# A change to a kernel

A Trainium2 kernel in Tile for eight cores. Each change is traced through the code before it is run; then its result is given, and at the end why.

## The inputs

From the reference program:

~~~python
kernel_name = 'mk_seq_preln_d1_jaxref_r4_a9ee1f'
~~~

The reference program's inputs, by name, type and shape, before any split over the cores:

~~~text
L0_attn_x: bfloat16 [2, 4096, 256]
L0_attn_Wq: bfloat16 [256, 256]
L0_attn_Wk: bfloat16 [256, 256]
L0_attn_Wv: bfloat16 [256, 256]
L0_attn_Wo: bfloat16 [256, 256]
L0_attn_lambda_q1: bfloat16 [16]
L0_attn_lambda_k1: bfloat16 [16]
L0_attn_lambda_q2: bfloat16 [16]
L0_attn_lambda_k2: bfloat16 [16]
L0_attn_ln_w: bfloat16 [32]
L0_attn_ln_b: bfloat16 [32]
L0_ffn_w_gate: bfloat16 [256, 8]
L0_ffn_c_fc: bfloat16 [8, 256, 768]
L0_ffn_c_proj: bfloat16 [8, 384, 256]
~~~

## The kernel

This version passes the check below. Lines that stand in the diff are not repeated here, as marked.

~~~python
import math
import numpy as np
import concourse.bass as bass
import concourse.tile as tile
from concourse import mybir
F32 = mybir.dt.float32
F16 = mybir.dt.float16
BF16 = mybir.dt.bfloat16
U32 = mybir.dt.uint32
ALU = mybir.AluOpType
ACTF = mybir.ActivationFunctionType
AX = mybir.AxisListType
P = 128
NT = 4
TOK = NT * P
E = 8
# ... lines 17 to 23 stand in the diff
def input_shard_spec():
    return {}
def kernel(tc, ins, outs):
    nc = tc.nc
    out = outs[0]
    x = ins["L0_attn_x"]
    const_np = np.zeros((P, P + 8), np.float32)
    const_np[:, 0:P] = np.eye(P)
    const_np[:, P:P + 8] = np.arange(8)[None, :]
    const_dram = nc.inline_tensor(const_np, name="constants")
    sel_np = np.zeros((8, 8, P), np.float16)
    for r in range(8):
        sel_np[r, :r, :] = 1.0
    sel_dram = nc.inline_tensor(sel_np.reshape(64, P), name="rank_select")
    smap_np = np.zeros((P, 8, 64), np.float16)
    for b in range(4):
        for c2 in range(2):
# ... lines 41 to 51 stand in the diff
    with contextlib.ExitStack() as st:
        cp = st.enter_context(tc.tile_pool(name="const", bufs=1))
        sb = st.enter_context(tc.tile_pool(name="work", bufs=1))
        ps = st.enter_context(tc.tile_pool(name="psum", bufs=1, space=bass.MemoryType.PSUM))
        def pst(shape, dt, tag, bufs):
# ... lines 57 to 63 stand in the diff
        nc.sync.dma_start(out=x_all[:, 0], in_=xf[bass.ds(pid * P, P), 0:NT, :])
        for i in (1, 0, 2):
            nc.scalar.dma_start(out=wqkv[:, :, i, :], in_=wq_src[i])
        nc.sync.dma_start(out=x_all[:, 1], in_=xf[bass.ds(pid * P, P), NT:2 * NT, :])
        lams = cp.tile([P, 4, 16], BF16, name="lams")
        for i, nm in enumerate(("lambda_q1", "lambda_k1", "lambda_q2", "lambda_k2")):
            nc.scalar.dma_start(out=lams[:, i, :], in_=ins["L0_attn_" + nm].rearrange("(o d) -> o d", o=1).broadcast_to([P, 16]))
        consts = cp.tile([P, P + 8], F32, name="consts")
        nc.scalar.dma_start(out=consts[:], in_=const_dram[:, :])
        wo = cp.tile([P, 2, D], BF16, name="wo")
        nc.scalar.dma_start(out=wo[:], in_=ins["L0_attn_Wo"].rearrange("(c p) f -> p c f", p=P))
        lnw32 = cp.tile([32, 2], BF16, name="lnw32")
        nc.scalar.dma_start(out=lnw32[:, 0:1], in_=ins["L0_attn_ln_w"].rearrange("(d o) -> d o", o=1))
        nc.scalar.dma_start(out=lnw32[:, 1:2], in_=ins["L0_attn_ln_b"].rearrange("(d o) -> d o", o=1))
        wg = cp.tile([P, 2, E], BF16, name="wg")
        nc.scalar.dma_start(out=wg[:], in_=ins["L0_ffn_w_gate"].rearrange("(c p) f -> p c f", p=P))
        sel = cp.tile([8, P], F16, name="sel")
        nc.sync.dma_start(out=sel[:], in_=sel_dram[bass.ds(pid * 8, 8), :])
        cfc = cp.tile([P, E, 2, 2 * F], BF16, name="cfc")
        cpj = cp.tile([P, E, 3, D], BF16, name="cpj")
        def load_expert(e):
            nc.sync.dma_start(out=cfc[:, e], in_=ins["L0_ffn_c_fc"][e].rearrange("(c p) f -> p c f", p=P))
            nc.sync.dma_start(out=cpj[:, e], in_=ins["L0_ffn_c_proj"][e].rearrange("(c p) f -> p c f", p=P))
        ident32 = consts[:, 0:P]
        iota8 = consts[:, P:P + 8]
# ... lines 89 to 113 stand in the diff
            rep = ident[0:32, 0:32].unsqueeze(1).broadcast_to([32, 4, 32])
            lrep = cp.tile([32, 4, 32], BF16, name="lrep")
            nc.gpsimd.tensor_copy(lrep[:], rep)
            nc.tensor.matmul(lw_ps[:, 0:2], lrep[:].rearrange("p a b -> p (a b)"), lnw32[:], start=True, stop=True)
            nc.scalar.copy(lnw[:], lw_ps[:, 0:2])
            lnws = cp.tile([P, 1], F32, name="lnws")
            nc.scalar.activation(lnws[:], lw_ps[:, 0:1], ACTF.Copy, scale=1.0 - LINIT)
# ... lines 121 to 264 stand in the diff
                nc.vector.max(out=top[:, j, :], in_=lg[:, j, :])
                nc.vector.max_index(out=idx[:, j, :], in_max=top[:, j, :], in_values=lg[:, j, :])
            idf = sb.tile([P, NT, 2], F32, tag="idf", name="idf", bufs=1)
            nc.vector.tensor_copy(idf[:], idx[:, :, 0:2])
            oh = sb.tile([P, NT, 2, E], F32, tag="oh", name="oh", bufs=1)
# ... lines 270 to 297 stand in the diff
            z = sb.tile([P, NT], F32, tag="z", name="z", bufs=1)
            nc.vector.tensor_reduce(out=z[:], in_=ld[:], op=ALU.add, axis=AX.X)
            nc.vector.reciprocal(z[:], z[:])
            wk = sb.tile([P, NT, 2], F32, tag="wk", name="wk", bufs=1)
            nc.vector.tensor_tensor(out=wk[:], in0=ld[:, :, 0:2], in1=z[:].unsqueeze(2).broadcast_to([P, NT, 2]), op=ALU.mult)
# ... lines 303 to 433 stand in the diff
~~~

## The check

Each version is built for the chip and then run in the instruction-level simulator with its race detector on. The run must end, and the outputs must be finite and agree with the reference within bounds. A version can fail by a data race, a semaphore race, a deadlock, NaN or inf, wrong values, a read of memory that it has not written, or a refusal by the build. The simulator fills memory that was never written with NaN and refuses most reads of bytes that still belong to an earlier tile. Tile gives a tile its slot at its first write; tiles of one tag take their slots in the order in which the code first writes them, while other ready work may be reordered; a deadlock over slots is found when the kernel is built.

## Change 1, to the kernel above

~~~diff
--- before.py
+++ after.py
@@ -17,7 +17,6 @@
 D = 256
 F = 384
 CAP = 1024.0
-CA = 192
 CB = 64
 LINIT = 0.8 - 0.6 * math.exp(-0.3 * 12)
 GROUPS = [list(range(8))]
@@ -41,11 +40,11 @@
             for p in range(P):
                 n, hh = p // 32, (p % 32) // 16
                 smap_np[p, b * 2 + c2, (n * 2 + hh) * 8 + (4 * c2 + n + b) % 8] = 1.0
-    half_np = np.zeros((P, 4 * P + CA), np.float16)
+    half_np = np.zeros((P, 4 * P + CB), np.float16)
     half_np[:, 0:P] = np.eye(P)
     half_np[:, P:2 * P] = np.triu(np.ones((P, P)), 1)
     half_np[:, 2 * P:3 * P] = 1.0
-    half_np[:, 4 * P:] = np.arange(1, CA + 1)[None, :]
+    half_np[:, 4 * P:] = np.arange(1, CB + 1)[None, :]
     half_dram = nc.inline_tensor(np.concatenate([half_np, smap_np.reshape(P, 512)], axis=1), name="half_constants")
     pid = nc.sync.partition_id()
     import contextlib
@@ -57,7 +56,7 @@
             return ps.tile(shape, dt, tag=tag, name=tag, bufs=bufs)
         x_all = cp.tile([P, 2, NT, D], BF16, name="x_all")
         xf = x.rearrange("b (j t) d -> t (b j) d", t=1024)
-        hc = cp.tile([P, 4 * P + CA + 512], F16, name="hc")
+        hc = cp.tile([P, 4 * P + CB + 512], F16, name="hc")
         wqkv = cp.tile([P, 2, 3, D], BF16, name="wqkv")
         wq_src = [ins[nm].rearrange("(c p) f -> p c f", p=P) for nm in ("L0_attn_Wq", "L0_attn_Wk", "L0_attn_Wv")]
         nc.scalar.dma_start(out=hc[:], in_=half_dram[:, :])
@@ -89,25 +88,28 @@
         ident = hc[:, 0:P]
         upper = hc[:, P:2 * P]
         ones = hc[:, 2 * P:3 * P]
-        iota1 = hc[:, 4 * P:4 * P + CA]
-        smap = hc[:, 4 * P + CA:].rearrange("p (u k) -> p u k", u=8)
+        iota1 = hc[:, 4 * P:4 * P + CB]
+        smap = hc[:, 4 * P + CB:].rearrange("p (u k) -> p u k", u=8)
         neghalf = cp.tile([P, NT * 8], F32, name="neghalf")
         nc.gpsimd.memset(neghalf[:], -0.5)
         wvp = cp.tile([P, 2, D], BF16, name="wvp")
         nc.gpsimd.tensor_copy(wvp[:].rearrange("p c (e m) -> p c e m", m=8), wqkv[:, :, 2, :].rearrange("p c (m e) -> p c e m", m=8))
+        identb = cp.tile([P, P], BF16, name="identb")
+        nc.gpsimd.tensor_copy(identb[:], ident)
         wg32 = cp.tile([P, 2, E], F32, name="wg32")
         nc.gpsimd.tensor_copy(wg32[:], wg[:])
-        lp = cp.tile([P, 2, 16], F32, name="lp")
-        nc.vector.tensor_tensor(out=lp[:], in0=lams[:, 0:4:2, :], in1=lams[:, 1:4:2, :], op=ALU.mult)
-        ls = cp.tile([P, 2], F32, name="ls")
-        nc.vector.tensor_reduce(out=ls[:], in_=lp[:], op=ALU.add, axis=AX.X)
-        le = cp.tile([P, 2], F32, name="le")
-        nc.scalar.activation(le[:], ls[:], ACTF.Exp)
+        wos = cp.tile([P, 2, D], F16, name="wos")
+        cb = cp.tile([1, D], F16, name="cb")
         neglam = cp.tile([P, 1], F32, name="neglam")
-        nc.vector.tensor_tensor(out=neglam[:], in0=le[:, 1:2], in1=le[:, 0:1], op=ALU.subtract)
-        nc.vector.tensor_scalar(out=neglam[:], in0=neglam[:], scalar1=-LINIT, scalar2=None, op0=ALU.add)
-        wos = cp.tile([P, 2, D], F16, name="wos")
-        cb = cp.tile([P, D], F32, name="cb")
+        def prep_lambda():
+            lp = cp.tile([P, 2, 16], F32, name="lp")
+            nc.vector.tensor_tensor(out=lp[:], in0=lams[:, 0:4:2, :], in1=lams[:, 1:4:2, :], op=ALU.mult)
+            ls = cp.tile([P, 2], F32, name="ls")
+            nc.vector.tensor_reduce(out=ls[:], in_=lp[:], op=ALU.add, axis=AX.X)
+            le = cp.tile([P, 2], F32, name="le")
+            nc.scalar.activation(le[:], ls[:], ACTF.Exp)
+            nc.vector.tensor_tensor(out=neglam[:], in0=le[:, 1:2], in1=le[:, 0:1], op=ALU.subtract)
+            nc.vector.tensor_scalar(out=neglam[:], in0=neglam[:], scalar1=-LINIT, scalar2=None, op0=ALU.add)
         def prep_wo():
             lnw = cp.tile([P, 2], BF16, name="lnw")
             lw_ps = pst([P, 512], F32, "rot", 3)
@@ -121,144 +123,160 @@
             nc.gpsimd.tensor_scalar(out=wos[:], in0=wo[:], scalar1=lnws[:], scalar2=None, op0=ALU.mult)
             cb_ps = pst([P, 512], F32, "rot", 3)
             for c in range(2):
-                nc.tensor.matmul(cb_ps[:, 0:D], lnw[:, 1:2].broadcast_to([P, P]), wo[:, c, :], start=(c == 0), stop=(c == 1))
-            nc.scalar.activation(cb[:], cb_ps[:, 0:D], ACTF.Copy, scale=1.0 - LINIT)
-        def layernorm_stats(src, tag):
-            st6 = sb.tile([P, NT, 6], F32, tag="st6" + tag, name="st6" + tag, bufs=2)
-            mv = sb.tile([P, NT, 2], F32, tag="mv" + tag, name="mv" + tag, bufs=2)
-            for j in range(NT):
+                nc.tensor.matmul(cb_ps[0:1, 0:D], lnw[:, 1:2], wo[:, c, :], start=(c == 0), stop=(c == 1))
+            nc.scalar.activation(cb[:], cb_ps[0:1, 0:D], ACTF.Copy, scale=1.0 - LINIT)
+        def rsqrt(dst, src, scale, eps, n):
+            if scale is None:
+                nc.gpsimd.tensor_scalar(out=dst, in0=src, scalar1=eps, scalar2=None, op0=ALU.add)
+            else:
+                nc.gpsimd.tensor_scalar(out=dst, in0=src, scalar1=scale, scalar2=eps, op0=ALU.mult, op1=ALU.add)
+            nc.gpsimd.tensor_tensor(out=dst, in0=dst, in1=neghalf[:, 0:n], op=ALU.pow)
+        GT = 2
+        GP = GT * P
+        def stats(src, tag):
+            st6 = sb.tile([P, GT, 6], F32, tag="st6" + tag, name="st6" + tag, bufs=2)
+            mv = sb.tile([P, GT, 2], F32, tag="mv" + tag, name="mv" + tag, bufs=2)
+            for j in range(GT):
                 nc.vector.bn_stats(st6[:, j, :], src[:, j, :])
                 nc.vector.bn_aggr(mv[:, j, :], st6[:, j, :])
-            rstd = sb.tile([P, NT], F32, tag="rstd" + tag, name="rstd" + tag, bufs=2)
-            nc.vector.tensor_scalar(out=rstd[:], in0=mv[:, :, 1], scalar1=1e-5, scalar2=None, op0=ALU.add)
-            nc.gpsimd.tensor_tensor(out=rstd[:], in0=rstd[:], in1=neghalf[:, 0:NT], op=ALU.pow)
+            rstd = sb.tile([P, GT], F32, tag="rstd" + tag, name="rstd" + tag, bufs=2)
+            rsqrt(rstd[:], mv[:, :, 1], None, 1e-5, GT)
             return mv, rstd
-        def attention(hf, S):
-            xs = x_all[:, hf]
-            mv, rstd = layernorm_stats(xs, "1")
-            xn = sb.tile([P, NT, D], F16, tag="xn", name="xn", bufs=2)
-            for j in range(NT):
+        class Half:
+            pass
+        halves = [Half(), Half()]
+        for hf, H in enumerate(halves):
+            H.x1 = cp.tile([P, NT, D], F32, name="x1_%d" % hf)
+            H.x2b = cp.tile([P, NT, D], F16, name="x2b_%d" % hf)
+            H.lg = cp.tile([P, NT, E], F32, name="lg_%d" % hf)
+        def attention(hf, gi):
+            H = halves[hf]
+            sl = slice(gi * GT, (gi + 1) * GT)
+            xs = x_all[:, hf, sl]
+            mv, rstd = stats(xs, "1")
+            yield
+            xn = sb.tile([P, GT, D], F16, tag="xn", name="xn", bufs=2)
+            for j in range(GT):
                 nc.vector.tensor_scalar(out=xn[:, j, :], in0=xs[:, j, :], scalar1=mv[:, j, 0:1], scalar2=rstd[:, j:j + 1],
                                         op0=ALU.subtract, op1=ALU.mult)
-            xt_ps = pst([P, 2, TOK], F16, "rot", 3)
-            for j in range(NT):
+            xt_ps = pst([P, 2, GP], F16, "rot", 3)
+            for j in range(GT):
                 for c in range(2):
                     nc.tensor.transpose(xt_ps[:, c, j * P:(j + 1) * P], xn[:, j, c * P:(c + 1) * P], ident)
-            xnT = sb.tile([P, 2, TOK], F16, tag="xnT", name="xnT", bufs=2)
+            xnT = sb.tile([P, 2, GP], F16, tag="xnT", name="xnT", bufs=2)
             nc.scalar.copy(xnT[:], xt_ps[:])
             yield
-            qT = sb.tile([P, 2, TOK], F16, tag="qT", name="qT", bufs=2)
-            kr = sb.tile([P, 4, 2, TOK], F16, tag="kr", name="kr", bufs=2)
-            vt = sb.tile([P, NT, 32, 8], F16, tag="vt", name="vt", bufs=2)
+            qT = sb.tile([P, 2, GP], F16, tag="qT", name="qT", bufs=2)
+            kr = sb.tile([P, 4, 2, GP], F16, tag="kr", name="kr", bufs=2)
+            vt = sb.tile([P, GT, 32, 8], F16, tag="vt", name="vt", bufs=2)
             for i, dst in ((1, kr[:, 0]), (0, qT[:])):
-                for c in range(2):
-                    pq = pst([P, TOK], F32, "rot", 3)
+                pq = pst([P, 2, GP], F32, "rot", 3)
+                for c in range(2):
                     for kc in range(2):
-                        nc.tensor.matmul(pq[:], wqkv[:, kc, i, c * P:(c + 1) * P], xnT[:, kc, :], start=(kc == 0), stop=(kc == 1))
-                    nc.scalar.copy(dst[:, c, :], pq[:])
+                        nc.tensor.matmul(pq[:, c, :], wqkv[:, kc, i, c * P:(c + 1) * P], xnT[:, kc, :], start=(kc == 0), stop=(kc == 1))
+                nc.scalar.copy(dst, pq[:])
                 if i == 1:
                     for b in range(1, 4):
                         n = P - 32 * b
                         nc.sync.dma_start(out=kr[0:n, b], in_=kr[32 * b:P, 0])
                         for c in range(2):
                             nc.sync.dma_start(out=kr[n:P, b, c], in_=kr[0:32 * b, 0, 1 - c])
-            yield
-            for jj in range(2):
-                pv = pst([P, 2, D], F32, "rot", 3)
-                for j in range(2):
-                    for kc in range(2):
-                        nc.tensor.matmul(pv[:, j, :], xnT[:, kc, (2 * jj + j) * P:(2 * jj + j + 1) * P], wvp[:, kc, :], start=(kc == 0), stop=(kc == 1))
-                nc.scalar.copy(vt[:, 2 * jj:2 * jj + 2].rearrange("p j e m -> p j (e m)"), pv[:])
-            sc = pst([P, NT, 2, 64], F32, "sc", 1)
+                yield
+            pv = pst([P, GT, D], F32, "rot", 3)
+            for j in range(GT):
+                for kc in range(2):
+                    nc.tensor.matmul(pv[:, j, :], xnT[:, kc, j * P:(j + 1) * P], wvp[:, kc, :], start=(kc == 0), stop=(kc == 1))
+            nc.scalar.copy(vt[:].rearrange("p j e m -> p j (e m)"), pv[:])
+            yield
+            sc = pst([P, GT, 2, 64], F32, "sc", 1)
             for b in range(4):
-                pr = sb.tile([P, 2, 2, TOK], F16, tag="pr", name="pr", bufs=2)
-                nc.vector.tensor_tensor(out=pr[:], in0=qT[:].unsqueeze(2).broadcast_to([P, 2, 2, TOK]),
-                                        in1=kr[:, b].unsqueeze(1).broadcast_to([P, 2, 2, TOK]), op=ALU.mult)
+                pr = sb.tile([P, 2, 2, GP], F16, tag="pr", name="pr", bufs=3)
+                nc.vector.tensor_tensor(out=pr[:], in0=qT[:].unsqueeze(2).broadcast_to([P, 2, 2, GP]),
+                                        in1=kr[:, b].unsqueeze(1).broadcast_to([P, 2, 2, GP]), op=ALU.mult)
                 for c in range(2):
                     for c2 in range(2):
-                        for j in range(NT):
+                        for j in range(GT):
                             nc.tensor.matmul(sc[:, j, c, :], pr[:, c, c2, j * P:(j + 1) * P], smap[:, b * 2 + c2, :],
                                              start=(b == 0 and c == 0 and c2 == 0 and j == 0), stop=(b == 3 and c2 == 1),
                                              skip_group_check=True)
                 yield
-            mx = sb.tile([P, NT * 16], F32, tag="mx", name="mx", bufs=2)
+            R = GT * 16
+            mx = sb.tile([P, R], F32, tag="mx", name="mx", bufs=2)
             scv = sc[:].rearrange("p j c (n m) -> p (j c n) m", m=8)
             nc.vector.tensor_reduce(out=mx[:], in_=scv, op=ALU.max, axis=AX.X)
-            sub = sb.tile([P, NT * 16, 8], F32, tag="sub", name="sub", bufs=1)
-            nc.vector.tensor_tensor(out=sub[:], in0=scv, in1=mx[:].unsqueeze(2).broadcast_to([P, NT * 16, 8]), op=ALU.subtract)
-            ex = sb.tile([P, NT * 16, 8], F16, tag="ex", name="ex", bufs=2)
+            sub = sb.tile([P, R, 8], F32, tag="sub", name="sub", bufs=2)
+            nc.vector.tensor_tensor(out=sub[:], in0=scv, in1=mx[:].unsqueeze(2).broadcast_to([P, R, 8]), op=ALU.subtract)
+            ex = sb.tile([P, R, 8], F16, tag="ex", name="ex", bufs=2)
             nc.scalar.activation(ex[:], sub[:], ACTF.Exp, scale=0.5)
             yield
-            sm = sb.tile([P, NT * 8, 2], F32, tag="sm", name="sm", bufs=2)
+            sm = sb.tile([P, R // 2, 2], F32, tag="sm", name="sm", bufs=2)
             nc.vector.tensor_reduce(out=sm[:].rearrange("p a h -> p (a h)"), in_=ex[:], op=ALU.add, axis=AX.X)
-            rs = sb.tile([P, NT * 8, 2], F32, tag="rs", name="rs", bufs=2)
+            rs = sb.tile([P, R // 2, 2], F32, tag="rs", name="rs", bufs=2)
             nc.vector.reciprocal(rs[:], sm[:])
             nc.vector.tensor_scalar(out=rs[:, :, 1], in0=rs[:, :, 1], scalar1=neglam[:], scalar2=None, op0=ALU.mult)
-            pw = sb.tile([P, NT * 16, 8], F32, tag="pw", name="pw", bufs=1)
-            nc.vector.tensor_tensor(out=pw[:], in0=ex[:], in1=rs[:].rearrange("p a h -> p (a h)").unsqueeze(2).broadcast_to([P, NT * 16, 8]), op=ALU.mult)
-            pm = sb.tile([P, NT, 8, 8], F16, tag="pm", name="pm", bufs=2)
+            pw = sb.tile([P, R, 8], F32, tag="pw", name="pw", bufs=2)
+            nc.vector.tensor_tensor(out=pw[:], in0=ex[:], in1=rs[:].rearrange("p a h -> p (a h)").unsqueeze(2).broadcast_to([P, R, 8]), op=ALU.mult)
+            pm = sb.tile([P, GT, 8, 8], F16, tag="pm", name="pm", bufs=2)
             pwv = pw[:].rearrange("p (a h) u -> p a h u", h=2)
             nc.vector.tensor_tensor(out=pm[:].rearrange("p j n m -> p (j n) m"), in0=pwv[:, :, 0, :], in1=pwv[:, :, 1, :], op=ALU.add)
-            at = sb.tile([P, NT, D], F32, tag="at", name="at", bufs=1)
-            for j in range(NT):
-                yield
-                eng = nc.gpsimd if j == NT - 1 else nc.vector
-                av = sb.tile([P, 8, 32, 8], F16, tag="av%d" % (j == NT - 1), name="av", bufs=1 + (j < NT - 1))
-                eng.tensor_tensor(out=av[:], in0=pm[:, j].unsqueeze(2).broadcast_to([P, 8, 32, 8]),
-                                  in1=vt[:, j].unsqueeze(1).broadcast_to([P, 8, 32, 8]), op=ALU.mult)
-                a1 = sb.tile([P, D, 4], F16, tag="a1%d" % (j == NT - 1), name="a1", bufs=1)
+            yield
+            at = pst([P, GT, D], F32, "at", 1)
+            for j in range(GT):
+                av = sb.tile([P, 8, 32, 8], F16, tag="av", name="av", bufs=3)
+                nc.vector.tensor_tensor(out=av[:], in0=pm[:, j].unsqueeze(2).broadcast_to([P, 8, 32, 8]),
+                                        in1=vt[:, j].unsqueeze(1).broadcast_to([P, 8, 32, 8]), op=ALU.mult)
                 avv = av[:].rearrange("p n e m -> p (n e) m")
-                eng.tensor_tensor(out=a1[:], in0=avv[:, :, 0:4], in1=avv[:, :, 4:8], op=ALU.add)
-                a2 = sb.tile([P, D, 2], F16, tag="a2%d" % (j == NT - 1), name="a2", bufs=1)
-                eng.tensor_tensor(out=a2[:], in0=a1[:, :, 0:2], in1=a1[:, :, 2:4], op=ALU.add)
-                eng.tensor_tensor(out=at[:, j, :], in0=a2[:, :, 0], in1=a2[:, :, 1], op=ALU.add)
-            yield
-            sq = sb.tile([P, NT, D], F32, tag="big", name="sq", bufs=2)
+                for m in range(8):
+                    nc.tensor.matmul(at[:, j, :], ident, avv[:, :, m], start=(m == 0), stop=(m == 7))
+                yield
+            sq = sb.tile([P, GT, D], F32, tag="sq", name="sq", bufs=2)
             nc.scalar.activation(sq[:], at[:], ACTF.Square)
-            ss = sb.tile([P, NT * 8], F32, tag="ss", name="ss", bufs=2)
+            ss = sb.tile([P, GT * 8], F32, tag="ss", name="ss", bufs=2)
             nc.vector.tensor_reduce(out=ss[:], in_=sq[:].rearrange("p j (n e) -> p (j n) e", e=32), op=ALU.add, axis=AX.X)
-            nc.vector.tensor_scalar(out=ss[:], in0=ss[:], scalar1=1.0 / 32.0, scalar2=1e-8, op0=ALU.mult, op1=ALU.add)
-            nc.gpsimd.tensor_tensor(out=ss[:], in0=ss[:], in1=neghalf[:], op=ALU.pow)
-            an = sb.tile([P, NT, D], F16, tag="an", name="an", bufs=1)
+            rsqrt(ss[:], ss[:], 1.0 / 32.0, 1e-8, GT * 8)
+            yield
+            an = sb.tile([P, GT, D], F16, tag="an", name="an", bufs=2)
             nc.vector.tensor_tensor(out=an[:].rearrange("p j (n e) -> p (j n) e", e=32), in0=at[:].rearrange("p j (n e) -> p (j n) e", e=32),
-                                    in1=ss[:].unsqueeze(2).broadcast_to([P, NT * 8, 32]), op=ALU.mult)
-            yield
-            an_ps = pst([P, 2, TOK], F16, "rot", 3)
-            for j in range(NT):
+                                    in1=ss[:].unsqueeze(2).broadcast_to([P, GT * 8, 32]), op=ALU.mult)
+            an_ps = pst([P, 2, GP], F16, "rot", 3)
+            for j in range(GT):
                 for c in range(2):
                     nc.tensor.transpose(an_ps[:, c, j * P:(j + 1) * P], an[:, j, c * P:(c + 1) * P], ident)
-            anT = sb.tile([P, 2, TOK], F16, tag="anT", name="anT", bufs=2)
+            anT = sb.tile([P, 2, GP], F16, tag="anT", name="anT", bufs=2)
             nc.scalar.copy(anT[:], an_ps[:])
-            xc = sb.tile([P, NT, D], F32, tag="big", name="xc", bufs=2)
-            nc.gpsimd.tensor_tensor(out=xc[:], in0=xs, in1=cb[:].unsqueeze(1).broadcast_to([P, NT, D]), op=ALU.add)
-            x1 = sb.tile([P, NT, D], F32, tag="x1", name="x1", bufs=2)
-            for jj in range(2):
-                xo = pst([P, 2, D], F32, "rot", 3)
-                for j in range(2):
-                    for c in range(2):
-                        nc.tensor.matmul(xo[:, j, :], anT[:, c, (2 * jj + j) * P:(2 * jj + j + 1) * P], wos[:, c, :], start=(c == 0), stop=(c == 1))
-                nc.vector.tensor_tensor(out=x1[:, 2 * jj:2 * jj + 2, :], in0=xo[:], in1=xc[:, 2 * jj:2 * jj + 2, :], op=ALU.add)
-            yield
-            mv2, rstd2 = layernorm_stats(x1, "2")
-            x2 = sb.tile([P, NT, D], F32, tag="big", name="x2", bufs=2)
-            for j in range(NT):
-                nc.vector.tensor_scalar(out=x2[:, j, :], in0=x1[:, j, :], scalar1=mv2[:, j, 0:1], scalar2=rstd2[:, j:j + 1],
-                                        op0=ALU.subtract, op1=ALU.mult)
-            x2b = sb.tile([P, NT, D], F16, tag="x2b", name="x2b", bufs=2)
-            nc.gpsimd.tensor_copy(x2b[:], x2[:])
-            x2T32 = sb.tile([P, 2, TOK], F32, tag="big", name="x2T32", bufs=2)
+            yield
+            xo = pst([P, GT, D], F32, "rot", 3)
+            for j in range(GT):
+                nc.tensor.matmul(xo[:, j, :], identb[:], xs[:, j, :], start=True, stop=False)
+                nc.tensor.matmul(xo[:, j, :], ones[0:1, :], cb[:], start=False, stop=False)
+                for c in range(2):
+                    nc.tensor.matmul(xo[:, j, :], anT[:, c, j * P:(j + 1) * P], wos[:, c, :], start=False, stop=(c == 1))
+            x1 = H.x1[:, sl]
+            nc.scalar.copy(x1, xo[:])
+            mv2, rstd2 = stats(xo, "2")
+            nb = sb.tile([P, GT], F32, tag="nb", name="nb", bufs=2)
+            nc.vector.scalar_tensor_tensor(out=nb[:], in0=mv2[:, :, 0], scalar=-1.0, in1=rstd2[:], op0=ALU.mult, op1=ALU.mult)
+            yield
+            x2 = sb.tile([P, GT, D], F32, tag="x2", name="x2", bufs=2)
+            for j in range(GT):
+                nc.scalar.activation(x2[:, j, :], x1[:, j, :], ACTF.Identity, bias=nb[:, j:j + 1], scale=rstd2[:, j:j + 1])
+            nc.gpsimd.tensor_copy(H.x2b[:, sl], x2[:])
+            tp = pst([P, 2, GP], F32, "rot", 3)
             for c in range(2):
-                tp = pst([P, TOK], F32, "rot", 3)
-                for j in range(NT):
-                    nc.tensor.transpose(tp[:, j * P:(j + 1) * P], x2[:, j, c * P:(c + 1) * P], ident32)
-                nc.scalar.copy(x2T32[:, c, :], tp[:])
-            lg_ps = pst([P, NT, E], F32, "rot", 3)
-            for j in range(NT):
+                for j in range(GT):
+                    nc.tensor.transpose(tp[:, c, j * P:(j + 1) * P], x2[:, j, c * P:(c + 1) * P], ident32)
+            x2T32 = sb.tile([P, 2, GP], F32, tag="x2T32", name="x2T32", bufs=2)
+            nc.scalar.copy(x2T32[:], tp[:])
+            yield
+            lg_ps = pst([P, GT, E], F32, "rot", 3)
+            for j in range(GT):
                 for c in range(2):
                     nc.tensor.matmul(lg_ps[:, j, :], x2T32[:, c, j * P:(j + 1) * P], wg32[:, c, :], start=(c == 0), stop=(c == 1))
-            lg = sb.tile([P, NT, E], F32, tag="lg", name="lg", bufs=1)
-            nc.vector.tensor_copy(lg[:], lg_ps[:])
-            yield
+            nc.vector.tensor_copy(H.lg[:, sl], lg_ps[:])
+            yield
+        def route(hf):
+            H = halves[hf]
+            lg = H.lg
             top = sb.tile([P, NT, 8], F32, tag="top", name="top", bufs=1)
             idx = sb.tile([P, NT, 8], U32, tag="idx", name="idx", bufs=1)
             for j in range(NT):
@@ -270,28 +288,32 @@
             for k in range(2):
                 nc.vector.tensor_tensor(out=oh[:, :, k, :], in0=idf[:, :, k:k + 1].broadcast_to([P, NT, E]),
                                         in1=iota8.unsqueeze(1).broadcast_to([P, NT, E]), op=ALU.is_equal)
-            msk = sb.tile([P, NT, E], F16, tag="msk", name="msk", bufs=2)
+            msk = cp.tile([P, NT, E], F16, name="msk%d" % hf)
             nc.vector.tensor_tensor(out=msk[:], in0=oh[:, :, 0, :], in1=oh[:, :, 1, :], op=ALU.add)
+            mskf = msk[:].rearrange("p j e -> p (j e)")
             cnt_ps = pst([1, NT * E], F32, "rot", 3)
-            nc.tensor.matmul(cnt_ps[:], ones[:, 0:1], msk[:].rearrange("p j e -> p (j e)"), start=True, stop=True)
+            nc.tensor.matmul(cnt_ps[:], ones[:, 0:1], mskf, start=True, stop=True)
             cnt = sb.tile([1, NT * E], F16, tag="cnt", name="cnt", bufs=2)
             nc.scalar.copy(cnt[:], cnt_ps[:])
-            yield
-            every = sb.tile([8, NT, E], F16, tag="every", name="every", bufs=2)
+            lpos = pst([P, NT * E], F32, "rot", 3)
+            if hf == 1:
+                mcum = sb.tile([P, NT, E], F16, tag="mcum", name="mcum", bufs=1)
+                nc.gpsimd.memset(mcum[:, 0, :], 0.0)
+                for j in range(NT - 1):
+                    nc.gpsimd.tensor_tensor(out=mcum[:, j + 1, :], in0=mcum[:, j, :], in1=msk[:, j, :], op=ALU.add)
+                nc.tensor.matmul(lpos[:], ones, mcum[:].rearrange("p j e -> p (j e)"), start=True, stop=False)
+            nc.tensor.matmul(lpos[:], upper, mskf, start=(hf == 0), stop=True)
+            H.lsel = cp.tile([P, NT, E], F16, name="lsel%d" % hf)
+            nc.vector.scalar_tensor_tensor(out=H.lsel[:].rearrange("p j e -> p (j e)"), in0=lpos[:], scalar=1.0,
+                                           in1=mskf, op0=ALU.add, op1=ALU.mult)
+            H.msk, H.cnt = msk, cnt
+            yield
+            H.every = cp.tile([8, NT, E], F16, name="every%d" % hf)
+            every = H.every
             with tc.collective(replica_groups=GROUPS, shared_outs=[every[:]], sems=1) as cc:
                 (recv,) = cc.sems
                 inc = cc.remote_dma_broadcast_einops(every[:].rearrange("r j e -> r (j e)"), cnt[:], remote_sem=recv, repeat="R p f -> S (R p) f")
                 cc.wait_inc(recv, inc, acquire=[every[:]])
-            mcum = sb.tile([P, NT, E], F16, tag="mcum", name="mcum", bufs=2)
-            nc.gpsimd.memset(mcum[:, 0, :], 0.0)
-            for j in range(NT - 1):
-                nc.gpsimd.tensor_tensor(out=mcum[:, j + 1, :], in0=mcum[:, j, :], in1=msk[:, j, :], op=ALU.add)
-            lpos = pst([P, NT * E], F32, "rot", 3)
-            nc.tensor.matmul(lpos[:], upper, msk[:].rearrange("p j e -> p (j e)"), start=True, stop=False)
-            nc.tensor.matmul(lpos[:], ones, mcum[:].rearrange("p j e -> p (j e)"), start=False, stop=True)
-            lsel = sb.tile([P, NT, E], F32, tag="lsel", name="lsel", bufs=2)
-            nc.vector.scalar_tensor_tensor(out=lsel[:].rearrange("p j e -> p (j e)"), in0=lpos[:], scalar=1.0,
-                                           in1=msk[:].rearrange("p j e -> p (j e)"), op0=ALU.add, op1=ALU.mult)
             ld = sb.tile([P, NT, E], F32, tag="ld", name="ld", bufs=1)
             nc.vector.tensor_tensor(out=ld[:], in0=top[:], in1=top[:, :, 0:1].broadcast_to([P, NT, E]), op=ALU.subtract)
             nc.scalar.activation(ld[:], ld[:], ACTF.Exp)
@@ -303,131 +325,184 @@
             nc.vector.tensor_tensor(out=oh[:], in0=oh[:], in1=wk[:].unsqueeze(3).broadcast_to([P, NT, 2, E]), op=ALU.mult)
             wt = sb.tile([P, NT, E], F32, tag="wt", name="wt", bufs=2)
             nc.vector.tensor_tensor(out=wt[:], in0=oh[:, :, 0, :], in1=oh[:, :, 1, :], op=ALU.add)
-            S.update(x1=x1, x2b=x2b, msk=msk, every=every, wt=wt, lsel=lsel)
-            yield
-        def positions(hf, S, prev):
-            every, msk, wt = S["every"], S["msk"], S["wt"]
-            cum = sb.tile([8, NT + 1, E], F16, tag="cum", name="cum", bufs=2)
-            if prev is None:
+            H.wt = wt
+            yield
+        def positions(hf):
+            H = halves[hf]
+            every, msk = H.every, H.msk
+            H.cum = cp.tile([8, NT + 1, E], F16, name="cum%d" % hf)
+            cum = H.cum
+            if hf == 0:
                 nc.gpsimd.memset(cum[:, 0, :], 0.0)
             else:
-                nc.gpsimd.tensor_copy(cum[:, 0, :], prev["cum"][:, NT, :])
+                nc.gpsimd.tensor_copy(cum[:, 0, :], halves[0].cum[:, NT, :])
             for j in range(NT):
                 nc.gpsimd.tensor_tensor(out=cum[:, j + 1, :], in0=cum[:, j, :], in1=every[:, j, :], op=ALU.add)
             pos = pst([P, NT * E], F32, "rot", 3)
             nc.tensor.matmul(pos[:], upper, msk[:].rearrange("p j e -> p (j e)"), start=True, stop=False)
             nc.tensor.matmul(pos[:], sel[:], every[:].rearrange("p j e -> p (j e)"), start=False, stop=False)
             nc.tensor.matmul(pos[:], ones[0:8, :], cum[:, 0:NT, :].rearrange("p j e -> p (j e)"), start=False, stop=True)
-            wv = sb.tile([P, NT, E], F16, tag="wv", name="wv", bufs=2)
-            nc.vector.scalar_tensor_tensor(out=wv[:].rearrange("p j e -> p (j e)"), in0=pos[:], scalar=CAP,
-                                           in1=wt[:].rearrange("p j e -> p (j e)"), op0=ALU.is_lt, op1=ALU.mult)
-            S.update(cum=cum, wv=wv)
+            H.wv = cp.tile([P, NT, E], F16, name="wv%d" % hf)
+            nc.vector.scalar_tensor_tensor(out=H.wv[:].rearrange("p j e -> p (j e)"), in0=pos[:], scalar=CAP,
+                                           in1=H.wt[:].rearrange("p j e -> p (j e)"), op0=ALU.is_lt, op1=ALU.mult)
             if hf == 1:
-                lv = sb.tile([P, NT, E], F32, tag="lv", name="lv", bufs=1)
-                nc.vector.scalar_tensor_tensor(out=lv[:].rearrange("p j e -> p (j e)"), in0=pos[:], scalar=CAP,
-                                               in1=S["lsel"][:].rearrange("p j e -> p (j e)"), op0=ALU.is_lt, op1=ALU.mult)
-                S["lsel"] = lv
-        def ffn(hf, S, C):
-            x1, x2b, lsel = S["x1"], S["x2b"], S["lsel"]
-            NQ = E * C // P
-            ohs = sb.tile([P, NT, E, C], F16, tag="ohs%d" % hf, name="ohs", bufs=1)
-            ys = sb.tile([P, NQ, D], F16, tag="ys%d" % hf, name="ys", bufs=1)
+                H.lval = sb.tile([P, NT, E], F16, tag="lval", name="lval", bufs=1)
+                nc.vector.scalar_tensor_tensor(out=H.lval[:].rearrange("p j e -> p (j e)"), in0=pos[:], scalar=CAP,
+                                               in1=H.lsel[:].rearrange("p j e -> p (j e)"), op0=ALU.is_lt, op1=ALU.mult)
+        def ffn_a():
+            H = halves[0]
+            C = 64
+            oh = sb.tile([P, E, 2, 2, C], F16, tag="ohA", name="ohA", bufs=1)
+            xg = sb.tile([P, 2, E, NT, C], BF16, tag="xgA", name="xgA", bufs=1)
+            for j in range(NT):
+                eng = nc.vector
+                eng.tensor_tensor(out=oh[:, :, j // 2, j % 2, :], in0=iota1.unsqueeze(1).broadcast_to([P, E, C]),
+                                  in1=H.lsel[:, j, :].unsqueeze(2).broadcast_to([P, E, C]), op=ALU.is_equal)
+                for c in range(2):
+                    gp = pst([P, E, C], F32, "fr", 2)
+                    nc.tensor.matmul(gp[:], H.x2b[:, j, c * P:(c + 1) * P], oh[:, :, j // 2, j % 2, :], start=True, stop=True)
+                    nc.scalar.copy(xg[:, c, :, j, :], gp[:])
+                yield
+            positions(0)
+            yield
+            ws_ps = pst([P, E, 2], F32, "rot", 3)
             for e in range(E):
                 for j in range(NT):
-                    (nc.gpsimd if (j % 2) else nc.vector).tensor_scalar(out=ohs[:, j, e, :], in0=iota1[:, 0:C], scalar1=lsel[:, j, e:e + 1], scalar2=None, op0=ALU.is_equal)
-            yield
-            ohf = ohs[:].rearrange("p j e c -> p j (e c)")
-            def pieces(e):
-                out_, s0 = [], e * C
-                while s0 < (e + 1) * C:
-                    n = min(P - s0 % P, (e + 1) * C - s0)
-                    out_.append((s0, n))
-                    s0 += n
-                return out_
-            ytiles = {}
-            S["pos_now"]()
-            wv = S["wv"]
-            ws_ps = pst([P, NQ], F32, "rot", 3)
-            for q in range(NQ):
-                es = sorted({(q * P) // C, (q * P + P - 1) // C})
-                for e in es:
-                    lo, hi = max(q * P, e * C), min(q * P + P, (e + 1) * C)
-                    for j in range(NT):
-                        nc.tensor.matmul(ws_ps[lo - q * P:hi - q * P, q:q + 1], ohf[:, j, lo:hi], wv[:, j, e:e + 1], start=(j == 0), stop=(j == NT - 1))
-            ws = sb.tile([P, NQ], F32, tag="ws%d" % hf, name="ws", bufs=1)
+                    b = (j % 2) * C
+                    nc.tensor.matmul(ws_ps[b:b + C, e, j // 2:j // 2 + 1], oh[:, e, j // 2, j % 2, :], H.wv[:, j, e:e + 1], start=True, stop=True)
+            ws = sb.tile([P, E, 2], F32, tag="wsA", name="wsA", bufs=1)
             nc.scalar.copy(ws[:], ws_ps[:])
+            oht = sb.tile([P, 2, E, P], F16, tag="ohtA", name="ohtA", bufs=1)
+            for jj in range(2):
+                tp = pst([P, E, P], F16, "fr", 2)
+                for e in range(E):
+                    nc.tensor.transpose(tp[:, e, :], oh[:, e, jj].rearrange("p a c -> p (a c)"), ident)
+                nc.vector.tensor_copy(oht[:, jj], tp[:])
+            yield
+            ys = sb.tile([P, E, 2, D], F16, tag="ysA", name="ysA", bufs=1)
             for e in range(E):
-                xg_ps = pst([P, 2, C], F32, "fr", 2)
-                for c in range(2):
-                    for j in range(NT):
-                        nc.tensor.matmul(xg_ps[:, c, :], x2b[:, j, c * P:(c + 1) * P], ohs[:, j, e, :], start=(j == 0), stop=(j == NT - 1))
-                xg = sb.tile([P, 2, C], BF16, tag="xg%d" % hf, name="xg", bufs=2)
-                nc.scalar.copy(xg[:], xg_ps[:])
-                hT = sb.tile([P, 3, C], F16, tag="hT%d" % hf, name="hT", bufs=2)
+                hT = sb.tile([P, 3, NT * C], F16, tag="hTA", name="hTA", bufs=2)
                 for f in range(3):
-                    ag = pst([P, 2, C], F32, "fr", 2)
+                    ag = pst([P, 2, NT * C], F32, "fr", 2)
                     for g in range(2):
                         for kc in range(2):
-                            nc.tensor.matmul(ag[:, g, :], cfc[:, e, kc, g * F + f * P:g * F + (f + 1) * P], xg[:, kc, :], start=(kc == 0), stop=(kc == 1))
-                    sl = sb.tile([P, C], BF16, tag="sl%d" % hf, name="sl", bufs=3)
+                            nc.tensor.matmul(ag[:, g, :], cfc[:, e, kc, g * F + f * P:g * F + (f + 1) * P],
+                                             xg[:, kc, e].rearrange("p j c -> p (j c)"), start=(kc == 0), stop=(kc == 1))
+                    sl = sb.tile([P, NT * C], BF16, tag="slA", name="slA", bufs=3)
                     nc.scalar.activation(sl[:], ag[:, 0, :], ACTF.Silu)
                     nc.vector.tensor_tensor(out=hT[:, f, :], in0=ag[:, 1, :], in1=sl[:], op=ALU.mult)
-                for s0, n in pieces(e):
-                    q, o = s0 // P, s0 % P
-                    if q not in ytiles:
-                        ytiles[q] = pst([P, D], F32, "y", 2)
+                yield
+                y = pst([P, 2, D], F32, "y", 1)
+                for jj in range(2):
                     for f in range(3):
-                        nc.tensor.matmul(ytiles[q][o:o + n, :], hT[:, f, s0 - e * C:s0 - e * C + n], cpj[:, e, f, :], start=(f == 0), stop=(f == 2))
-                    if o + n == P:
-                        nc.scalar.activation(ys[:, q, :], ytiles[q][:], ACTF.Copy, scale=ws[:, q:q + 1])
-                yield
-            o = sb.tile([P, NT, D], BF16, tag="o", name="o", bufs=2)
+                        nc.tensor.matmul(y[:, jj, :], hT[:, f, jj * P:(jj + 1) * P], cpj[:, e, f, :], start=(f == 0), stop=(f == 2))
+                for jj in range(2):
+                    nc.scalar.activation(ys[:, e, jj, :], y[:, jj, :], ACTF.Copy, scale=ws[:, e, jj:jj + 1])
+                yield
             for jj in range(2):
-                yc = pst([P, 2, D], F32, "y", 2)
+                yc = pst([P, 2, D], F32, "y", 1)
+                for jp in range(2):
+                    for e in range(E):
+                        nc.tensor.matmul(yc[:, jp, :], oht[jp * C:(jp + 1) * C, jj, e, :], ys[jp * C:(jp + 1) * C, e, jj, :], start=(e == 0), stop=(e == E - 1))
+                o = sb.tile([P, 2, D], BF16, tag="o", name="o", bufs=4)
+                nc.vector.tensor_tensor(out=o[:], in0=yc[:], in1=H.x1[:, 2 * jj:2 * jj + 2, :], op=ALU.add)
+                send(0, jj, o)
+                yield
+        def ffn_b():
+            H = halves[1]
+            C = CB
+            oh = sb.tile([P, NT, E, C], F16, tag="ohB", name="ohB", bufs=1)
+            for j in range(NT):
+                eng = nc.vector
+                eng.tensor_tensor(out=oh[:, j], in0=iota1.unsqueeze(1).broadcast_to([P, E, C]),
+                                  in1=H.lval[:, j, :].unsqueeze(2).broadcast_to([P, E, C]), op=ALU.is_equal)
+            xg = sb.tile([P, 2, E, C], BF16, tag="xgB", name="xgB", bufs=1)
+            for c in range(2):
+                gp = pst([P, E, C], F32, "fr", 2)
+                for j in range(NT):
+                    nc.tensor.matmul(gp[:], H.x2b[:, j, c * P:(c + 1) * P], oh[:, j], start=(j == 0), stop=(j == NT - 1))
+                if c:
+                    nc.vector.tensor_copy(xg[:, c], gp[:])
+                else:
+                    nc.scalar.copy(xg[:, c], gp[:])
+            hT = sb.tile([P, 3, E, C], F16, tag="hTB", name="hTB", bufs=1)
+            for f in range(3):
+                ag = [pst([P, E, C], F32, "fr", 2), pst([P, E, C], F32, "rot", 3)]
+                for g in range(2):
+                    for e in range(E):
+                        for kc in range(2):
+                            nc.tensor.matmul(ag[g][:, e, :], cfc[:, e, kc, g * F + f * P:g * F + (f + 1) * P], xg[:, kc, e, :], start=(kc == 0), stop=(kc == 1))
+                sl = sb.tile([P, E, C], BF16, tag="slB", name="slB", bufs=2)
+                nc.scalar.activation(sl[:], ag[0][:], ACTF.Silu)
+                nc.vector.tensor_tensor(out=hT[:, f], in0=ag[1][:], in1=sl[:], op=ALU.mult)
+            ws_ps = pst([P, E // 2], F32, "rot", 3)
+            for e in range(E):
+                b = (e % 2) * C
+                for j in range(NT):
+                    nc.tensor.matmul(ws_ps[b:b + C, e // 2:e // 2 + 1], oh[:, j, e, :], H.wv[:, j, e:e + 1], start=(j == 0), stop=(j == NT - 1))
+            ws = sb.tile([P, E // 2], F32, tag="wsB", name="wsB", bufs=1)
+            nc.vector.tensor_copy(ws[:], ws_ps[:])
+            oht = sb.tile([P, NT, 4, P], F16, tag="ohtB", name="ohtB", bufs=1)
+            for jj in range(2):
+                tp = pst([P, 2, 4, P], F16, "fr", 2)
                 for j in range(2):
-                    jn = 2 * jj + j
-                    oht = sb.tile([P, 12 * P], F16, tag="oht", name="oht", bufs=2)
-                    for q0 in range(0, NQ, 8):
-                        nq = min(8, NQ - q0)
-                        tp = pst([P, 8, P], F16, "fr", 2)
-                        for q in range(nq):
-                            nc.tensor.transpose(tp[:, q, :], ohf[:, jn, (q0 + q) * P:(q0 + q + 1) * P], ident)
-                        nc.vector.tensor_copy(oht[:, q0 * P:(q0 + nq) * P], tp[:, 0:nq, :].rearrange("p q t -> p (q t)"))
-                    for q in range(NQ):
-                        nc.tensor.matmul(yc[:, j, :], oht[:, q * P:(q + 1) * P], ys[:, q, :], start=(q == 0), stop=(q == NQ - 1))
-                nc.vector.tensor_tensor(out=o[:, 2 * jj:2 * jj + 2, :], in0=yc[:], in1=x1[:, 2 * jj:2 * jj + 2, :], op=ALU.add)
-            S["o"] = o
-            yield
-        def send(hf, o):
-            rcv = sb.tile([P, 8, NT * D], BF16, tag="rcv", name="rcv", bufs=1)
+                    for q in range(4):
+                        nc.tensor.transpose(tp[:, j, q, :], oh[:, 2 * jj + j, 2 * q:2 * q + 2, :].rearrange("p a c -> p (a c)"), ident)
+                nc.scalar.copy(oht[:, 2 * jj:2 * jj + 2], tp[:])
+            ys = sb.tile([P, 4, D], F16, tag="ysB", name="ysB", bufs=1)
+            for qq in range(2):
+                y = pst([P, 2, D], F32, "rot", 3)
+                for q in range(2):
+                    for a in range(2):
+                        e = 4 * qq + 2 * q + a
+                        for f in range(3):
+                            nc.tensor.matmul(y[a * C:(a + 1) * C, q, :], hT[:, f, e, :], cpj[:, e, f, :], start=(f == 0), stop=(f == 2))
+                for q in range(2):
+                    if q:
+                        nc.vector.tensor_scalar(out=ys[:, 2 * qq + q, :], in0=y[:, q, :], scalar1=ws[:, 2 * qq + q:2 * qq + q + 1], scalar2=None, op0=ALU.mult)
+                    else:
+                        nc.scalar.activation(ys[:, 2 * qq + q, :], y[:, q, :], ACTF.Copy, scale=ws[:, 2 * qq + q:2 * qq + q + 1])
+            for jj in range(2):
+                yc = pst([P, 2, D], F32, "fr", 2)
+                for jp in range(2):
+                    for q in range(4):
+                        nc.tensor.matmul(yc[:, jp, :], oht[:, 2 * jj + jp, q, :], ys[:, q, :], start=(q == 0), stop=(q == 3))
+                o = sb.tile([P, 2, D], BF16, tag="o", name="o", bufs=4)
+                nc.vector.tensor_tensor(out=o[:], in0=yc[:], in1=H.x1[:, 2 * jj:2 * jj + 2, :], op=ALU.add)
+                send(1, jj, o)
+        def send(hf, jj, o):
+            rcv = sb.tile([P, 8, 2, D], BF16, tag="rcv", name="rcv", bufs=3)
             with tc.collective(replica_groups=GROUPS, shared_outs=[rcv[:]], sems=1) as cc:
                 (recv,) = cc.sems
-                inc = cc.remote_dma_broadcast_einops(rcv[:], o[:].rearrange("p j d -> p (j d)"), remote_sem=recv, repeat="R p f -> S p R f")
+                inc = cc.remote_dma_broadcast_einops(rcv[:].rearrange("p r j d -> p r (j d)"), o[:].rearrange("p j d -> p (j d)"), remote_sem=recv, repeat="R p f -> S p R f")
                 cc.wait_inc(recv, inc, acquire=[rcv[:]])
             ov = out[hf].rearrange("(j r p) d -> j p r d", p=P, r=8)
-            rv = rcv[:].rearrange("p r (j d) -> p r j d", j=NT)
-            for j in range(NT):
-                nc.sync.dma_start(out=ov[j], in_=rv[:, :, j, :])
-        def run(gen, n=99):
-            for _ in range(n):
-                if next(gen, "end") == "end":
-                    return
-        SA, SB = {}, {}
-        ga, gb = attention(0, SA), attention(1, SB)
-        run(ga, 3)
-        prep_wo()
-        run(gb, 1)
-        for e in range(E):
-            load_expert(e)
-        run(ga, 14)
-        run(gb, 17)
-        run(ga)
-        SA["pos_now"] = lambda: positions(0, SA, None)
-        fa = ffn(0, SA, CA)
-        run(fa)
-        send(0, SA["o"])
-        run(gb)
-        positions(1, SB, SA)
-        SB["pos_now"] = lambda: None
-        run(ffn(1, SB, CB))
-        send(1, SB["o"])
+            for j in range(2):
+                nc.sync.dma_start(out=ov[2 * jj + j], in_=rcv[:, :, j, :])
+        def after(first, *rest):
+            yield from first
+            for r in rest:
+                yield from r()
+        g00, g01, g10, g11 = attention(0, 0), attention(0, 1), attention(1, 0), attention(1, 1)
+        def wo_stage():
+            prep_lambda()
+            yield
+            prep_wo()
+            yield
+            for e in range(E):
+                load_expert(e)
+                yield
+        tail = after(route(0), ffn_a)
+        plan = [(0, g00), (3, wo_stage()), (8, g01), (2 * 8, g10), (3 * 8, g11), (8 + 18, tail)]
+        done = set()
+        step = 0
+        while len(done) < len(plan):
+            for i, (s0, gen) in enumerate(plan):
+                if step >= s0 and i not in done:
+                    if next(gen, "end") == "end":
+                        done.add(i)
+            step += 1
+        for _ in route(1):
+            pass
+        positions(1)
+        ffn_b()
~~~

### Trace

1. The diff, in order.
 - `CA` goes; in `half_np`, `hc`, `iota1` and `smap`, `CB` = 64 takes its place.
 - `identb` is new; lambda work moves into `prep_lambda`; `cb` becomes a `[1, D]` F16 row.
 - `attention` handles two tiles per call (`GT` = 2), with PSUM tags `rot` 3, `sc` 1 and `at` 1. `at` is summed by eight identity matmuls. `xo` takes the residual and `cb` through the PE.
 - `route` and `positions` move results to per-half constants; `lsel` is per tile for half 0.
 - `ffn_a` and `ffn_b` replace `ffn`, with tags `fr` 2 and `y` 1.
 - `send` runs four times with `rcv` bufs 3 and `o` bufs 4. The generators run from `plan`.

2. Constants. `hc` has 512 + 64 + 512 = 1088 columns. The concatenated source has (512 + 64) + 512 = 1088. `iota1` is columns 512..575 and `smap` 576..1087, which is 8 x 64. These agree.

3. PSUM and SBUF space. Tags take 3 + 1 + 1 + 2 + 1 = 8 banks. The largest shapes are `[P, 2, 256]` F32, `[P, 8, 64]` F32 and `[P, 8, 128]` F16, each 2048 bytes, so each fits one bank. In SBUF, constants come to about 64 KB, attention tiles 57 KB, `ffn_a` 33 KB, `ffn_b` 17 KB, `rcv` 24.6 KB and small tiles a few KB. That is near 199,000 bytes against about 212,800, a margin above 5 KiB.

4. Do interleaved generators ask for a slot whose release lies later in code? `attention` has 18 yields. `sc` is first written in segment 5 and last read in segment 9; `at` lives from 11 to 14; `kr` from 2 to 8. Starts are 0, 8, 16 and 24. So `g00` finishes `at` at step 14 and `g01` first writes it at 19; `sc` is released at 9 and taken at 13. The last pair, `g10` and `g11`, repeats the same offset of 8. `rot`, `fr` and `y` tiles are consumed inside the segment that fills them. No cycle appears.

5. Who writes before the first read? `neglam` is written at step 3 and read in segment 10. `wos` and `cb` are written at step 4 and read at step 15. Experts load at steps 5 to 12. `tail` starts at step 26, after `g01` writes `H.lg` in segment 17, step 25. `H.wt` is set before `route` ends, and `ffn_a` begins after that. `route(1)` runs after all plans finish, and `halves[0].cum` was written by `positions(0)`.

6. Attention arithmetic. `sc` starts only at b=c=c2=j=0, which clears the bank's bits. Other columns then find clear bits and overwrite first, as the Trainium skill's PSUM page allows. R = 32 = 2 x 2 x 8, matching `scv`. For `at`, `ident` times `avv[:, :, m]` over m = 0..7 keeps each token on its partition and sums m. `nb` is -mean x rstd, so the Identity activation gives (x - mean) x rstd. GpSimd's `rsqrt` touches only SBUF; 16 columns of `neghalf` lie within its 32.

7. `xo`: `identb` x `xs` is K=128; `ones[0:1, :]` x `cb` is K=1, out `[128, 256]`; then two K=128 matmuls. Only the first has `start`. Each j group finishes before the next. `ones` row 0 sits on partition 0, as `cb` does, and that matmul overlaps the rows of the full-array matmuls around it, so it is no disjoint row tile.

8. Routing in half 0: `lsel` is 1 + rank within the tile. 128 tokens x 2 picks over 8 experts average 32 slots against C = 64. Half 1 adds `mcum`, so ranks run over 512 tokens, but `lval` keeps only `pos` below 1024. Half 0 holds 4096 x 2 / 8 = 1024 per expert on average, so few remain. Values stay exact in F16.

9. `ffn_a` index check. For j = 0, `oh[:, :, 0, 0, :]`; j = 1, `oh[:, :, 0, 1, :]`; j = 3, `oh[:, :, 1, 1, :]`. The transpose of `oh[:, e, jj]` gives rows (a, c), so rows 0..63 hold tile 2jj and rows 64..127 tile 2jj + 1. `hT[:, f, jj * P:(jj + 1) * P]` yields the same row order, and `ws_ps[b:b + C, e, j // 2]` matches. `ws_ps` matmuls have K = 128 with outputs at partitions 0 or 64: these are column tiles on disjoint quadrants.

10. The combine in `ffn_a`:
`nc.tensor.matmul(yc[:, jp, :], oht[jp * C:(jp + 1) * C, jj, e, :], ys[jp * C:(jp + 1) * C, e, jj, :], start=(e == 0), stop=(e == E - 1))`.
For jp = 0, e = 0..7, both operands start at partition 0 with K = 64: row tile 0. For jp = 1 they start at partition 64: row tile 64. The output is partitions 0..127, in bytes 0..1023 for jp = 0 and 1024..2047 for jp = 1. Both are inside `yc`, one 2 KiB bank, across all four quadrants.
Does anything separate jp = 0, e = 7 from jp = 1, e = 0? They are adjacent on TensorE, with no other engine between, since `yc` is read only after both. No semaphore stands between them. The Trainium skill's TensorE page says matmuls in different row groups run concurrently in the array, starting about 4 ns apart, although they complete in order. Its PSUM page says different row tiles may not access one bank at the same time, that two such writes in one bank x quadrant raise the collision, and that software must synchronise them. Different columns of the bank do not help.
Tile gives two TensorE instructions queue order only, and that does not cover row tiles. With N = 256 columns each, the two streams overlap at that boundary, once for jj = 0 and again for jj = 1.

11. Does a sibling place share this? `ffn_b` combines with K = 128, `oht[:, 2 * jj + jp, q, :]`, so one full row tile. Its `y[a * C:(a + 1) * C, q, :]` has K = 128 and disjoint output quadrants. In `positions`, the K = 8 operands start at partition 0, as does K = 128, so no disjoint row tiles arise. The finding is confined to `yc` in `ffn_a`.

12. Collectives. `rcv` slot 0 is reused by the fourth send; the earlier code reused its single slot through the same `shared_outs` and `acquire`, now with three slots. `o` has four slots for four sends. The order of collectives is the same on every core. The output rows `ov[2 * jj + j]` are distinct.

13. Weighing. Capacity skew is only possible. The `yc` writes are adjacent on every schedule that leaves the code's order, from row tiles 0 and 64 into one bank, with nothing ordering them. Shapes, space and slots build. The forecast is a PSUM bank conflict between two TensorE writes in `ffn_a`'s combine.

Verdict before the run: it fails with a data race (chance of passing: 22 in 100).

### Result

The version failed with a data race.

~~~text
concourse.bass_interp.WorkerRaceCondition: Worker process crashed during simulation: 1 (exit code 1), 2 (exit code 1), 3 (exit code 1), 4 (exit code 1), 5 (exit code 1), 6 (exit code 1), 7 (exit code 1), 8 (exit code 1)
Worker 1 raised bass_rust.PsumBankConflict: PSUM bank conflict (core 0): PE WRITE(y_1315) and the earlier PE WRITE(y_1315) both use PSUM bank 7, partitions 0-31, and nothing orders them: the earlier instruction is PE instruction #1080 and engine PE is only synchronized with PE instructions through #1064. PSUM collision: two Tensor Engine matmuls from different row tiles (stationary operands at SBUF partitions 0 and 64, tiling mode 64x128) write the same PSUM bank quadrant (partitions 0-127 and 0-127) without ordering. The PE array runs different row tiles of one tiling mode concurrently; on tr [cut]
Prior Instruction I-1323 :  PE Matmult out=[dt.float32@y_1315_set:[[512, 128], [1, 256]]] in=[dt.float16@ysA_968_set+3584:[[4096, 64], [1, 256]], dt.float16@ohtA_938_set+896:[[2048, 64], [1, 128]]] start_tensor_calc=False stop_tensor_calc=True tile_size=(64, 128) tile_position=(0, 0) ldweights=False  layer=timed_kernel
Current Instruction I-1324 :  PE Matmult out=[dt.float32@y_1315_set+256:[[512, 128], [1, 256]]] in=[dt.float16@ysA_968_set+262144:[[4096, 64], [1, 256]], dt.float16@ohtA_938_set+131072:[[2048, 64], [1, 128]]] start_tensor_calc=True stop_tensor_calc=False tile_size=(64, 128) tile_position=(64, 0) ldweights=False  layer=timed_kernel
Prior Instruction Traceback:
File "kernel.py", line 502, in kernel
if next(gen, "end") == "end":
File "kernel.py", line 485, in after
yield from r()
File "kernel.py", line 406, in ffn_a
nc.tensor.matmul(yc[:, jp, :], oht[jp * C:(jp + 1) * C, jj, e, :], ys[jp * C:(jp + 1) * C, e, jj, :], start=(e == 0), stop=(e == E - 
~~~

## Trying a fix

Step 10 found this fault. The message's I-1323 is jp = 0, e = 7 at row tile 0; I-1324 is jp = 1, e = 0 at row tile 64. Both write y_1315 in bank 7. Here each row tile can get its own PSUM tile, which is one way to keep them apart; the message is cut.

~~~diff
--- before.py
+++ after.py
@@ -401,10 +401,11 @@
                 yield
             for jj in range(2):
-                yc = pst([P, 2, D], F32, "y", 1)
+                yc = [pst([P, D], F32, "y", 1), pst([P, D], F32, "fr", 2)]
                 for jp in range(2):
                     for e in range(E):
-                        nc.tensor.matmul(yc[:, jp, :], oht[jp * C:(jp + 1) * C, jj, e, :], ys[jp * C:(jp + 1) * C, e, jj, :], start=(e == 0), stop=(e == E - 1))
+                        nc.tensor.matmul(yc[jp][:], oht[jp * C:(jp + 1) * C, jj, e, :], ys[jp * C:(jp + 1) * C, e, jj, :], start=(e == 0), stop=(e == E - 1))
                 o = sb.tile([P, 2, D], BF16, tag="o", name="o", bufs=4)
-                nc.vector.tensor_tensor(out=o[:], in0=yc[:], in1=H.x1[:, 2 * jj:2 * jj + 2, :], op=ALU.add)
+                for jp in range(2):
+                    nc.vector.tensor_tensor(out=o[:, jp, :], in0=yc[jp][:], in1=H.x1[:, 2 * jj + jp, :], op=ALU.add)
                 send(0, jj, o)
                 yield
~~~

Row tile 0 now writes only the "y" slot and row tile 64 only an "fr" slot. Before a slot is written again, the VectorE add has read it. PSUM stays at 8 banks, and both tiles are used up within their segment, so no slot cycle is expected. The run stopped before ffn_b and perhaps before some sends, so a fault there, or more than 64 picks of one expert in a tile, may still show. Chance of passing: 72 in 100.

The patched version passed the check.

The run confirms that separate PSUM tiles remove the conflict and that no second fault stood behind it in this check; the patched version was not run on a chip. This cures the fault: row tile 0 keeps the "y" bank and row tile 64 gets an "fr" bank. It gives up the single add over both halves of `o` for two, and holds one "fr" slot during each pass. The printed lines show no other place to mend.

## Why change 1 failed

The rule is in the message and in the Trainium skill's PSUM page: different row tiles may not access one bank at the same time, and software must keep them apart. Before the change the combine took `oht[:, q * P:(q + 1) * P]` and `ys[:, q, :]`, all 128 partitions, so it had no second row tile.

A chip would be harmed: the PSUM page reports a measured error 1004 for such writes at four or more columns, and these have 256.

The trace in hindsight. The forecast of a failure was right, by the right cause, and step 10 decided it.

Step 4 says "`sc` is released at 9 and taken at 13", which holds with segments and steps both counted from 0.

The patched version passed, so the slots, space and routing that steps 3, 4 and 8 weighed also held in this check, with its inputs.

To carry over. When a change makes TensorE contract over partition slices that lie in different row tiles, such as slices that start at 0 and at 64, check that no two writes from different row tiles of one tiling mode reach the same PSUM bank and 32-partition quadrant with nothing but queue order between them. A separate PSUM tile for each row tile is one way to keep them apart; disjoint columns of one bank are not.
